# A change to a kernel

A Trainium2 kernel in raw Bass. Each change is traced through the code before it is run; then its result is given, and at the end why.

## The inputs

From the reference program:

~~~python
kernel_name = 'mk_cond_resid_d1_seqx_r4_ac04f9'
~~~

The reference program's inputs, by name, type and shape:

~~~text
x: float32 [32, 64, 1024]
cond_512: float32 [32, 128]
L0_cond_weights: float32 [4, 64, 64, 3]
L0_cond_biases: float32 [4, 64]
L0_cond_mod_w: float32 [4, 64, 128]
L0_cond_mod_b: float32 [4, 64]
~~~

## The kernel

This version passes the check below.

~~~python
from contextlib import ExitStack
import concourse.bass as bass
from concourse import mybir
F32 = mybir.dt.float32
F32R = mybir.dt.float32r
ACT = mybir.ActivationFunctionType
ALU = mybir.AluOpType
AX_X = mybir.AxisListType.X
P = 128
PASSES = ((0, 0), (0, 1), (1, 0))
BLUR = (1, 3, 3, 1)
BLURS = (1, 6, 15, 20, 15, 6, 1)
V_S0, V_A0, V_B0, V_E1, V_E2, V_D3, V_C, V_SB1, V_SB2, NVEC = range(10)
def modulated_conv_kernel(nc, x, cond, weights, biases, mod_w, mod_b, out):
    B, C, L = x.shape
    LAYERS, _, _, K = weights.shape
    STYLE = cond.shape[1]
    PAIRS = B // 2
    HALF = L // 2
    SCALE2 = 1.0 / (C * K * K)
    SCALE = float(SCALE2 ** 0.5)
    EPS = 1e-8
    BP = B + 2
    XW = L + 12
    NXS = HALF + 6
    NJ = (HALF + 4) // 2
    NM = HALF - 2
    NR, NA, NF, NH = 3, 2, 5, 7
    EDGE = 3
    ctx = ExitStack()
    with ctx:
        def sb(name, shape, dt=F32):
            return ctx.enter_context(nc.sbuf_tensor(name, shape, dt))
        def ps(name, shape):
            return ctx.enter_context(nc.psum_tensor(name, shape, F32))
        def sem(name):
            return ctx.enter_context(nc.semaphore(name))
        def per_slot(make, name, *a):
            return [make(f"{name}{s}", *a) for s in range(2)]
        ident = sb("ident", [P, P])
        wn = sb("wn", [C, LAYERS, C, K])
        mwn = sb("mwn", [P, 2, STYLE])
        cn = sb("cn", [B, STYLE])
        bn = sb("bn", [LAYERS, 2, C])
        biases2 = sb("biases2", [P, 2, LAYERS])
        mbias, bias = biases2[:, 0], biases2[:, 1]
        mwT = sb("mwT", [P, LAYERS, 2, C])
        cT = sb("cT", [P, B])
        style = sb("style", [P, LAYERS, B])
        style2 = sb("style2", [P, LAYERS, B])
        wsq = sb("wsq", [C, LAYERS, C, K])
        wsum = sb("wsum", [C, LAYERS, C])
        wsumT = sb("wsumT", [C, LAYERS, 2, C])
        dt_ = sb("dt_", [P, LAYERS, B])
        dq = sb("dq", [P, LAYERS, B])
        dr = sb("dr", [P, LAYERS, B])
        da = sb("da", [P, LAYERS, B])
        dm = sb("dm", [P, LAYERS, B])
        vec = sb("vec", [P, NVEC, BP])
        coef = sb("coef", [C, len(BLURS) + len(BLUR), 1])
        prod = sb("prod", [C, K, len(BLURS), C])
        blur1 = sb("blur1", [C, 2 * NF, C])
        blur = sb("blur", [C, 2, 6, C])
        F_st = sb("F_st", [P, NF, C])
        V_st = sb("V_st", [P, 2, P])
        V_hl = sb("V_hl", [P, 2, 2, P], F32R)
        G_mv = sb("G_mv", [P, NA, C])
        w0T = sb("w0T", [P, K, C])
        w0_st = sb("w0_st", [P, 2, P])
        sqrt_warm = sb("sqrt_warm", [P, 1])
        w0_hl = sb("w0_hl", [P, 2, 2, P], F32R)
        y_st = sb("y_st", [C, 6, C])
        z_st = sb("z_st", [P, 3, P])
        o_st = sb("o_st", [P, 3, C])
        xe = sb("xe", [C, 2, B, 8])
        xse = sb("xse", [C, 2, B, 8])
        x0e = sb("x0e", [C, 2, B, 7])
        ye = sb("ye", [P, 2, B, 6])
        ze = sb("ze", [P, 2, B, 5])
        yc = sb("yc", [P, B])
        zc = sb("zc", [P, B])
        oe = sb("oe", [C, B, 2, EDGE])
        xin = [per_slot(sb, f"xin{par}_", [P, XW]) for par in range(2)]
        xs = per_slot(sb, "xs", [P, 2, NXS], F32R)
        xr = [per_slot(sb, f"xr{par}_", [C, L]) for par in range(2)]
        x0f = per_slot(sb, "x0f", [P, 2, NJ])
        x0 = per_slot(sb, "x0", [P, 2, 2 * NJ], F32R)
        A_sb = sb("A_sb", [P, 2, NA, 2, C], F32R)
        R_sb = per_slot(sb, "R_sb", [P, NR, C])
        H_hl = sb("H_hl", [P, 2, NH, C], F32R)
        H_st = per_slot(sb, "H_st", [P, 2, NH + 1, C], F32R)
        ot = per_slot(sb, "ot", [C, L])
        p_l0 = per_slot(ps, "p_l0", [P, 2, 512])
        p_out = per_slot(ps, "p_out", [P, 512])
        p_R = ps("p_R", [P, 512])
        p_H = ps("p_H", [P, 512])
        padded = sem("padded")
        zeroed = sem("zeroed")
        ident_made = sem("ident_made")
        w_loaded = sem("w_loaded")
        mw_loaded = sem("mw_loaded")
        cond_loaded = sem("cond_loaded")
        b_loaded = sem("b_loaded")
        e_loaded = sem("e_loaded")
        x_loaded = [per_slot(sem, f"x_loaded{par}_") for par in range(2)]
        put = {n: sem(f"put_{n}") for n in ("styleT", "w0T", "w2T", "wsumT", "style", "demod", "GT", "FT", "oT",
                                            "x0e", "ye", "ze", "oe", "zc", "oc")}
        coef_made = sem("coef_made")
        blur_step = sem("blur_step")
        blurred = {n: sem(f"blurred_{n}") for n in ("1_twice", "3", "1")}
        copied = {n: sem(f"copied_{n}") for n in ("styleT", "w0_st", "w0T", "wsumT", "V_st", "w0h", "G_mv", "F_st", "Vh", "w2T", "o_st")}
        made = {n: sem(f"made_{n}") for n in ("wsum", "style2", "dt", "s0", "vec", "V", "w0l", "y_st",
                                              "zc", "xse", "x0e", "ye", "ze", "yc", "c", "oe")}
        dve_step = sem("dve_step")
        act_step = sem("act_step")
        sqrt_done = sem("sqrt_done")
        xh_made = per_slot(sem, "xh_made")
        xl_made = per_slot(sem, "xl_made")
        xr_made = per_slot(sem, "xr_made")
        l0_done = per_slot(sem, "l0_done")
        x0_evac = per_slot(sem, "x0_evac")
        x0h_made = per_slot(sem, "x0h_made")
        x0l_made = per_slot(sem, "x0l_made")
        Ah_made = per_slot(sem, "Ah_made")
        Al_made = per_slot(sem, "Al_made")
        R_done = sem("R_done")
        R_evac = per_slot(sem, "R_evac")
        H_done = sem("H_done")
        Hh_made = sem("Hh_made")
        Hl_made = sem("Hl_made")
        H_placed = per_slot(sem, "H_placed")
        main_done = per_slot(sem, "main_done")
        out_made = per_slot(sem, "out_made")
        edge_put = per_slot(sem, "edge_put")
        stored = per_slot(sem, "stored")
        def wait(eng, s, value):
            if not isinstance(value, int) or value > 0:
                eng.wait_ge(s, value)
        def col(v, n, lo=0, hi=P):
            return vec[lo:hi, v, bass.ds(n, 1)]
        block = ctx.enter_context(nc.Block())
        @block.gpsimd
        def _(pool):
            pool.memset(ident[:], 0.0).then_inc(zeroed, 1)
            pool.wait_ge(zeroed, 1)
            pool.affine_select(out=ident[:], in_=ident[:], compare_op=ALU.not_equal, fill=1.0, base=0,
                               pattern=[[-1, P]], channel_multiplier=1).then_inc(ident_made, 1)
            for j, v in enumerate(BLURS + BLUR):
                pool.memset(coef[:, j], float(v)).then_inc(coef_made, 1)
            for t in (blur1, blur, z_st, xe, x0e, ye, ze):
                pool.memset(t[:], 0.0).then_inc(zeroed, 1)
            count = 8
            for s in range(2):
                for rows, block in ((slice(0, C), NH), (slice(C, P), 0)):
                    pool.wait_ge(zeroed, count)
                    pool.memset(H_st[s][rows, :, block, :].bitcast(F32), 0.0).then_inc(zeroed, 1)
                    count += 1
            pool.wait_ge(zeroed, count)
            pool.wait_ge(w_loaded, 16)
            pool.wait_ge(coef_made, len(BLURS + BLUR))
            n_step = 0
            for dst, layer, j0, n, name in ((blur1[:], 1, 0, len(BLURS), "1_twice"),
                                            (blur[:, 1], 3, len(BLURS), len(BLUR), "3"),
                                            (blur[:, 0], 1, len(BLURS), len(BLUR), "1")):
                for k in range(K):
                    pool.tensor_tensor(prod[:, k, 0:n], wn[:, layer, :, k].unsqueeze(1).to_broadcast([C, n, C]),
                                       coef[:, j0:j0 + n].to_broadcast([C, n, C]), ALU.mult).then_inc(blur_step, 1)
                    n_step += 1
                for k in range(K):
                    pool.wait_ge(blur_step, n_step)
                    pool.tensor_tensor(dst[:, k:k + n], dst[:, k:k + n], prod[:, k, 0:n], ALU.add)\
                        .then_inc(blurred[name] if k == K - 1 else blur_step, 1)
                    n_step += k < K - 1
                pool.wait_ge(blurred[name], 1)
                if name == "1_twice":
                    pool.wait_ge(made["s0"], 1)
                    pool.wait_ge(e_loaded, 32)
                    for side in range(2):
                        pool.tensor_tensor(xse[:, side], xe[:, side],
                                           vec[0:C, V_S0, 0:B].unsqueeze(2).to_broadcast([C, B, 8]), ALU.mult)\
                            .then_inc(made["xse"], 1)
            pool.wait_ge(made["oe"], 1)
            def put_edges(p):
                for s in range(2):
                    wait(pool, stored[s], 16 * p)
                    n = p * 2 + s
                    pool.tensor_copy(ot[s][:, 0:EDGE], oe[:, bass.ds(n, 1), 0, :].rearrange("c a n -> c (a n)"))\
                        .then_inc(edge_put[s], 1)
                    pool.tensor_copy(ot[s][:, L - EDGE:L], oe[:, bass.ds(n, 1), 1, :].rearrange("c a n -> c (a n)"))\
                        .then_inc(edge_put[s], 1)
            put_edges(0)
            with pool.Fori(1, PAIRS) as p:
                put_edges(p)
        @block.sync
        def _(sp):
            sp.dma_start(mwn[:], mod_w.rearrange("(t l) c s -> (l c) t s", t=2)).then_inc(mw_loaded, 16)
            sp.dma_start(cn[:], cond).then_inc(cond_loaded, 16)
            sp.dma_start(wn[:], weights.rearrange("l o i k -> o l i k")).then_inc(w_loaded, 16)
            sp.dma_start(bn[:, 0, :], mod_b).then_inc(b_loaded, 16)
            sp.dma_start(bn[:, 1, :], biases).then_inc(b_loaded, 16)
            def load(s, p, par):
                n = p * 2 + s
                wait(sp, xl_made[s], p - 1)
                wait(sp, xr_made[s], p - 1)
                src = x[bass.ds(n, 1), :, :].rearrange("a c l -> (a c) l")
                sp.dma_start(xin[par][s][0:C, 2:2 + L], src).then_inc(x_loaded[par][s], 16)
                sp.dma_start(xin[par][s][C:P, 1:1 + L], src).then_inc(x_loaded[par][s], 16)
            def place_H(p):
                wait(sp, Hl_made, p + 1)
                wait(sp, main_done[1], p)
                sp.dma_start(H_st[1][0:C, :, 0:NH, :].bitcast(F32), H_hl[C:P].bitcast(F32)).then_inc(H_placed[1], 16)
                sp.dma_start(H_st[1][C:P, :, 1:NH + 1, :].bitcast(F32), H_hl[C:P].bitcast(F32)).then_inc(H_placed[1], 16)
            def store(s, p):
                n = p * 2 + s
                wait(sp, out_made[s], 2 * (p + 1))
                wait(sp, edge_put[s], 2 * (p + 1))
                dst = out[bass.ds(n, 1), :, :].rearrange("a c l -> (a c) l")
                sp.dma_start(dst, ot[s][:]).then_inc(stored[s], 16)
            sp.wait_ge(padded, 8)
            load(0, 0, 0)
            load(1, 0, 0)
            load(0, 1, 1)
            load(1, 1, 1)
            sp.wait_ge(zeroed, 5)
            sp.dma_start(xe[:, 0, :, 1:8], x[:, :, 0:7].rearrange("b c n -> c b n")).then_inc(e_loaded, 16)
            sp.dma_start(xe[:, 1, :, 0:7], x[:, :, L - 7:L].rearrange("b c n -> c b n")).then_inc(e_loaded, 16)
            place_H(0)
            def turn(p, par):
                load(0, p + 2, par)
                store(0, p)
                load(1, p + 2, par)
                place_H(p + 1)
                store(1, p)
            load(0, 2, 0)
            load(1, 2, 0)
            place_H(1)
            store(0, 0)
            store(1, 0)
            turn(1, 1)
            with sp.Fori(1, PAIRS // 2 - 1) as i:
                turn(i * 2, 0)
                turn(i * 2 + 1, 1)
            p = PAIRS - 2
            store(0, p)
            place_H(p + 1)
            store(1, p)
            for s in range(2):
                store(s, PAIRS - 1)
            for s in range(2):
                sp.wait_ge(stored[s], 16 * PAIRS)
        @block.tensor
        def _(pe):
            pe.wait_ge(ident_made, 1)
            pe.wait_ge(mw_loaded, 16)
            pe.wait_ge(cond_loaded, 16)
            for t in range(2):
                pe.transpose(p_l0[0][:, 0, t * P:(t + 1) * P], mwn[:, t, :], ident[:])
            pe.transpose(p_l0[0][:, 0, 2 * P:2 * P + B], cn[:], ident[0:B, 0:B]).then_inc(put["styleT"], 1)
            pe.wait_ge(w_loaded, 16)
            def taps_transposed(l, c0):
                for k in range(K):
                    for h in range(2):
                        ins = pe.matmul(p_out[0][h * C:(h + 1) * C, c0 + k * C:c0 + (k + 1) * C], wn[:, l, :, k],
                                        ident[0:C, 0:C], start=True, stop=True)
                return ins
            taps_transposed(0, 0).then_inc(put["w0T"], 1)
            pe.wait_ge(copied["styleT"], 1)
            for l in range(LAYERS):
                ins = pe.matmul(p_l0[0][:, 1, l * B:(l + 1) * B], mwT[:, l].rearrange("p a c -> p (a c)"), cT[:],
                                start=True, stop=True)
            pe.wait_ge(b_loaded, 32)
            for j in range(2):
                b0 = LAYERS * B + j * LAYERS
                for h in range(2):
                    ins = pe.matmul(p_l0[0][h * C:(h + 1) * C, 1, b0:b0 + LAYERS], bn[:, j, :],
                                    ident[0:LAYERS, 0:LAYERS], start=True, stop=True)
            ins.then_inc(put["style"], 1)
            pe.wait_ge(made["wsum"], 1)
            for l in range(LAYERS):
                ins = pe.transpose(p_l0[1][0:C, 0, l * C:(l + 1) * C], wsum[:, l, :], ident[0:C, 0:C])
            ins.then_inc(put["wsumT"], 1)
            pe.wait_ge(zeroed, 2)
            for h, block, k in ((0, 0, 2), (1, 0, None), (0, 1, 0), (1, 1, 1)):
                c0 = block * C
                ins = pe.matmul(p_out[1][h * C:(h + 1) * C, c0:c0 + C], wn[:, 3, :, 0 if k is None else k],
                                blur1[:, 2 * NF - 1] if k is None else ident[0:C, 0:C], start=True, stop=True)
            ins.then_inc(put["GT"], 1)
            pe.wait_ge(copied["wsumT"], 1)
            pe.wait_ge(made["style2"], 1)
            for l in range(LAYERS):
                ins = pe.matmul(p_l0[1][:, 1, l * B:(l + 1) * B], wsumT[:, l].rearrange("p a c -> p (a c)"),
                                style2[0:C, l, :], start=True, stop=True)
            ins.then_inc(put["demod"], 1)
            def compose_R(p):
                for s in range(2):
                    wait(pe, Al_made[s], p + 1)
                    wait(pe, R_evac[s], p)
                for q, (a, b) in enumerate(PASSES):
                    for st in range(2):
                        ins = pe.matmul(p_R[:, st * 2 * C:(st + NA) * 2 * C], V_hl[:, a, st, :],
                                        A_sb[:, b].rearrange("p a s c -> p (a s c)"),
                                        start=(q == 0 and st == 0), stop=(q == 2 and st == 1),
                                        skip_group_check=True)
                ins.then_inc(R_done, 1)
            def compose_H(p):
                wait(pe, Hl_made, p)
                wait(pe, R_evac[0], p + 1)
                wait(pe, R_evac[1], p + 1)
                for c in range(NF):
                    for s in range(2):
                        ins = pe.matmul(p_H[s * C:(s + 1) * C, c * C:(c + NR) * C], F_st[:, c, :],
                                        R_sb[s][:].rearrange("p a c -> p (a c)"), start=(c == 0), stop=(c == NF - 1),
                                        skip_group_check=True)
                ins.then_inc(H_done, 1)
            def layer0(s, p):
                wait(pe, xl_made[s], p + 1)
                wait(pe, x0_evac[s], p)
                for bank in range(2):
                    for q, (a, b) in enumerate(PASSES):
                        for st in range(2):
                            e0 = bank * NJ + st
                            ins = pe.matmul(p_l0[s][:, bank, 0:NJ], w0_hl[:, a, st, :], xs[s][:, b, e0:e0 + NJ],
                                            start=(q == 0 and st == 0), stop=(q == 2 and st == 1))
                ins.then_inc(l0_done[s], 1)
            def main(s, p):
                if s == 0:
                    wait(pe, H_placed[0], 2 * (p + 1))
                else:
                    wait(pe, H_placed[1], 32 * (p + 1))
                wait(pe, x0l_made[s], p + 1)
                wait(pe, out_made[s], 2 * p)
                for q, (a, b) in enumerate(PASSES):
                    for t in range(4):
                        blk = NH - 1 - 2 * t
                        ins = pe.matmul(p_out[s][:, 0:NM],
                                        H_st[s][:, a, blk:blk + 2, :].rearrange("p a c -> p (a c)"),
                                        x0[s][:, b, t:t + NM], start=(q == 0 and t == 0), stop=(q == 2 and t == 3))
                ins.then_inc(main_done[s], 1)
            pe.wait_ge(made["w0l"], 1)
            pe.wait_ge(made["style2"], 1)
            pe.wait_ge(copied["styleT"], 1)
            layer0(0, 0)
            pe.wait_ge(made["dt"], 1)
            layer0(1, 0)
            pe.wait_ge(blurred["1_twice"], 1)
            for m in range(NF):
                ins = pe.transpose(p_H[:, m * C:(m + 1) * C],
                                   blur1[:, 2 * m:2 * m + 2, :].rearrange("p t i -> p (t i)"), ident[0:C, 0:C])
            ins.then_inc(put["FT"], 1)
            pe.wait_ge(copied["w0T"], 1)
            taps_transposed(2, K * C).then_inc(put["w2T"], 1)
            pe.wait_ge(made["V"], 1)
            compose_R(0)
            pe.wait_ge(copied["w2T"], 1)
            pe.wait_ge(made["yc"], 1)
            for k in range(3):
                ins = pe.matmul(p_out[0][:, 0:B], z_st[:, k, :], yc[:], start=(k == 0), stop=(k == 2))
            ins.then_inc(put["zc"], 1)
            pe.wait_ge(copied["F_st"], 1)
            compose_H(0)
            pe.wait_ge(blurred["3"], 1)
            pe.wait_ge(copied["G_mv"], 1)
            for m in range(3):
                ins = pe.transpose(p_out[1][:, (NA + m) * C:(NA + m + 1) * C],
                                   blur[:, 1, 2 * m:2 * m + 2, :].rearrange("p t i -> p (t i)"), ident[0:C, 0:C])
            ins.then_inc(put["oT"], 1)
            compose_R(1)
            pe.wait_ge(made["zc"], 1)
            pe.wait_ge(copied["o_st"], 1)
            for k in range(3):
                ins = pe.matmul(p_out[1][0:C, 0:B], o_st[:, k, :], zc[:], start=(k == 0), stop=(k == 2))
            ins.then_inc(put["oc"], 1)
            layer0(0, 1)
            pe.wait_ge(zeroed, 12)
            p_e = p_l0[1][:, 0]
            def edge_x0():
                pe.wait_ge(made["xse"], 2)
                pe.wait_ge(x0_evac[1], 1)
                for k in range(K):
                    for side in range(2):
                        ins = pe.matmul(p_e[side * C:(side + 1) * C, 0:B * 6], w0T[0:C, k, :],
                                        xse[:, side, :, k:k + 6], start=(k == 0), stop=(k == K - 1),
                                        skip_group_check=True)
                ins.then_inc(put["x0e"], 1)
            def edge_y():
                pe.wait_ge(made["x0e"], 1)
                pe.wait_ge(made["y_st"], 1)
                for k in range(K):
                    c = 4 - 2 * k
                    ins = pe.matmul(p_e[:, 0:2 * B * 5], y_st[:, c:c + 2, :].rearrange("p a c -> p (a c)"),
                                    x0e[:, :, :, k:k + 5], start=(k == 0), stop=(k == K - 1))
                ins.then_inc(put["ye"], 1)
            def edge_z():
                pe.wait_ge(made["ye"], 1)
                pe.wait_ge(Hl_made, 2)
                for k in range(3):
                    ins = pe.matmul(p_H[:, 0:2 * B * 4], z_st[:, k, :], ye[:, :, :, k:k + 4],
                                    start=(k == 0), stop=(k == 2))
                ins.then_inc(put["ze"], 1)
            def edge_out():
                pe.wait_ge(made["ze"], 1)
                for k in range(3):
                    for side in range(2):
                        ins = pe.matmul(p_H[side * C:(side + 1) * C, 0:B * EDGE], o_st[:, k, :],
                                        ze[:, side, :, k:k + EDGE], start=(k == 0), stop=(k == 2),
                                        skip_group_check=True)
                ins.then_inc(put["oe"], 1)
            def turn(p):
                main(0, p)
                compose_R(p + 1)
                layer0(0, p + 1)
                compose_H(p + 1)
                main(1, p)
                layer0(1, p + 1)
            edge_x0()
            main(0, 0)
            edge_y()
            compose_H(1)
            pe.wait_ge(made["c"], 1)
            main(1, 0)
            edge_z()
            layer0(1, 1)
            edge_out()
            with pe.Fori(1, PAIRS - 1) as p:
                turn(p)
            main(0, PAIRS - 1)
            main(1, PAIRS - 1)
        @block.scalar
        def _(act):
            def copy(o, a, signal=act_step):
                act.activation(o, a, ACT.Copy).then_inc(signal, 1)
            act.wait_ge(padded, 1)
            act.activation(sqrt_warm[:], xin[0][0][:, 0:1], ACT.Sqrt)
            act.wait_ge(put["styleT"], 1)
            copy(cT[:], p_l0[0][:, 0, 2 * P:2 * P + B])
            for h in range(2):
                copy(mwT[:, :, h, :], p_l0[0][:, 0, 0:2 * P].rearrange("p (l c) -> p l c", c=C),
                     copied["styleT"] if h else act_step)
            act.wait_ge(padded, 9)
            act.wait_ge(put["w0T"], 1)
            wT = p_out[0][:, 0:3 * C].rearrange("p (k c) -> p k c", c=C)
            copy(w0_st[0:C, 0, 0:C], wT[0:C, 0])
            copy(w0_st[C:P, 0, 0:C], wT[C:P, 1])
            copy(w0_st[C:P, 0, C:P], wT[C:P, 0])
            copy(w0_st[0:C, 1, 0:C], wT[0:C, 2])
            copy(w0_st[0:C, 1, C:P], wT[0:C, 1])
            copy(w0_st[C:P, 1, C:P], wT[C:P, 2], copied["w0_st"])
            act.wait_ge(copied["w0_st"], 1)
            copy(w0_hl[:, 0], w0_st[:], copied["w0h"])
            copy(w0T[:], wT, copied["w0T"])
            act.wait_ge(put["wsumT"], 1)
            for h in range(2):
                copy(wsumT[:, :, h, :], p_l0[1][0:C, 0, 0:LAYERS * C].rearrange("p (l c) -> p l c", c=C),
                     copied["wsumT"] if h else act_step)
            def split_x(s, p, par, use):
                wait(act, x_loaded[par][s], 32 * (use + 1))
                wait(act, l0_done[s], p)
                act.activation(xs[s][:, 0, 0:NXS - 1], xin[par][s][:, 0:2 * NXS - 2:2], ACT.Copy,
                               scale=col(V_S0, p * 2 + s)).then_inc(xh_made[s], 1)
            def make_A(s, p):
                wait(act, R_done, p)
                act.activation(A_sb[:, 0, :, s], G_mv[:], ACT.Copy, scale=col(V_E2, p * 2 + s)).then_inc(Ah_made[s], 1)
            def evac_R(s, p):
                wait(act, R_done, p + 1)
                wait(act, H_done, p)
                act.activation(R_sb[s][:], p_R[:, 0:NR * 2 * C].rearrange("p (a s c) -> p a s c", s=2, c=C)[:, :, s],
                               ACT.Copy, scale=col(V_E1, p * 2 + s)).then_inc(R_evac[s], 1)
            def evac_x0(s, p):
                wait(act, l0_done[s], p + 1)
                wait(act, x0l_made[s], p)
                n = p * 2 + s
                act.activation(x0f[s][:], p_l0[s][:, :, 0:NJ], ACT.Identity, scale=col(V_A0, n),
                               bias=col(V_B0, n)).then_inc(x0_evac[s], 1)
            def evac_H(p):
                wait(act, H_done, p + 1)
                wait(act, H_placed[0], 2 * p)
                wait(act, H_placed[1], 32 * p)
                act.activation(H_hl[:, 0], p_H[:, 0:NH * C].rearrange("p (a c) -> p a c", c=C), ACT.Copy)\
                   .then_inc(Hh_made, 1)
            def residual(s, p, par):
                wait(act, out_made[s], 2 * (p - 1))
                act.activation(xr[par][s][:], xin[par][s][0:C, 2:2 + L], ACT.Identity, bias=col(V_C, p * 2 + s, 0, C))\
                   .then_inc(xr_made[s], 1)
            act.wait_ge(made["s0"], 1)
            split_x(0, 0, 0, 0)
            split_x(1, 0, 0, 0)
            act.wait_ge(put["GT"], 1)
            copy(G_mv[:], p_out[1][:, 0:NA * C].rearrange("p (a c) -> p a c", c=C), copied["G_mv"])
            act.wait_ge(w_loaded, 16)
            act.wait_ge(padded, 11)
            V = [wn[:, 2, :, K - 1 - b] for b in range(K)]
            copy(V_st[0:C, 0, 0:C], V[0])
            copy(V_st[C:P, 0, 0:C], V[1])
            copy(V_st[C:P, 0, C:P], V[0])
            copy(V_st[0:C, 1, 0:C], V[2])
            copy(V_st[0:C, 1, C:P], V[1])
            copy(V_st[C:P, 1, C:P], V[2], copied["V_st"])
            act.wait_ge(made["dt"], 1)
            act.activation(dq[:], dt_[:], ACT.Sqrt).then_inc(sqrt_done, 1)
            act.wait_ge(copied["V_st"], 1)
            copy(V_hl[:, 0], V_st[:], copied["Vh"])
            act.wait_ge(made["vec"], 1)
            act.wait_ge(copied["G_mv"], 1)
            make_A(0, 0)
            make_A(1, 0)
            evac_x0(0, 0)
            act.wait_ge(put["FT"], 1)
            act.activation(F_st[:], p_H[:, 0:NF * C].rearrange("p (a c) -> p a c", c=C), ACT.Copy,
                           scale=1.0 / 32).then_inc(copied["F_st"], 1)
            act.wait_ge(zeroed, 4)
            act.wait_ge(put["w2T"], 1)
            w2T = p_out[0][:, 3 * C:6 * C].rearrange("p (k c) -> p k c", c=C)
            copy(z_st[C:P, 0, 0:C], w2T[C:P, 0])
            copy(z_st[0:C, 1, 0:C], w2T[0:C, 1])
            copy(z_st[0:C, 1, C:P], w2T[0:C, 0])
            copy(z_st[C:P, 1, 0:C], w2T[C:P, 2])
            copy(z_st[C:P, 1, C:P], w2T[C:P, 1])
            copy(z_st[0:C, 2, C:P], w2T[0:C, 2], copied["w2T"])
            evac_R(0, 0)
            evac_R(1, 0)
            make_A(0, 1)
            make_A(1, 1)
            evac_x0(1, 0)
            split_x(0, 1, 1, 0)
            evac_H(0)
            act.wait_ge(put["oT"], 1)
            act.activation(o_st[:], p_out[1][:, NA * C:(NA + 3) * C].rearrange("p (a c) -> p a c", c=C), ACT.Copy,
                           scale=0.125).then_inc(copied["o_st"], 1)
            evac_R(0, 1)
            evac_R(1, 1)
            make_A(0, 2)
            make_A(1, 2)
            evac_x0(0, 1)
            split_x(1, 1, 1, 0)
            act.wait_ge(made["c"], 1)
            residual(0, 0, 0)
            residual(1, 0, 0)
            evac_H(1)
            residual(0, 1, 1)
            residual(1, 1, 1)
            evac_x0(1, 1)
            def turn(p, par, use):
                split_x(0, p + 1, 1 - par, use)
                evac_R(0, p + 1)
                evac_R(1, p + 1)
                make_A(0, p + 2)
                make_A(1, p + 2)
                evac_x0(0, p + 1)
                split_x(1, p + 1, 1 - par, use)
                residual(0, p + 1, 1 - par)
                evac_H(p + 1)
                residual(1, p + 1, 1 - par)
                evac_x0(1, p + 1)
            with act.Fori(0, PAIRS // 2 - 1) as i:
                turn(i * 2 + 1, 1, i + 1)
                turn(i * 2 + 2, 0, i + 1)
        @block.vector
        def _(dve):
            n_step = [0]
            def step(ins, name=None):
                if name:
                    ins.then_inc(made[name], 1)
                    last[0] = (made[name], 1)
                else:
                    n_step[0] += 1
                    ins.then_inc(dve_step, 1)
                    last[0] = (dve_step, n_step[0])
            last = [None]
            def then():
                dve.wait_ge(*last[0])
            def tt(o, a, b, op, name=None):
                step(dve.tensor_tensor(o, a, b, op), name)
            def ts(o, a, s1, s2=None, op0=ALU.mult, op1=ALU.bypass, name=None):
                if s2 is None:
                    step(dve.tensor_scalar(o, a, s1, None, op0), name)
                else:
                    step(dve.tensor_scalar(o, a, s1, s2, op0, op1), name)
            def stt(o, a, s1, b, op0, op1, name=None):
                step(dve.scalar_tensor_tensor(out=o, in0=a, scalar=s1, in1=b, op0=op0, op1=op1), name)
            for par in range(2):
                for s in range(2):
                    dve.memset(xin[par][s][:, 0:2], 0.0).then_inc(padded, 1)
                    dve.memset(xin[par][s][:, L:XW], 0.0).then_inc(padded, 1)
            for t in (w0_st, vec, V_st):
                dve.memset(t[:], 0.0).then_inc(padded, 1)
            dve.wait_ge(w_loaded, 16)
            tt(wsq[:], wn[:], wn[:], ALU.mult)
            then()
            step(dve.tensor_reduce(wsum[:], wsq[:], AX_X, ALU.add), "wsum")
            dve.wait_ge(put["style"], 1)
            dve.wait_ge(padded, 10)
            ts(biases2[:].rearrange("p j l -> p (j l)"), p_l0[0][:, 1, LAYERS * B:LAYERS * (B + 2)], 1.0)
            then()
            tt(style[:], p_l0[0][:, 1, 0:LAYERS * B].rearrange("p (l b) -> p l b", b=B),
               mbias.unsqueeze(2).to_broadcast([P, LAYERS, B]), ALU.add)
            then()
            ts(vec[:, V_S0, 0:B], style[:, 0, :], 1.0, name="s0")
            tt(style2[:], style[:], style[:], ALU.mult, "style2")
            def make_A(s, p):
                wait(dve, Ah_made[s], p + 1)
                dve.scalar_tensor_tensor(out=A_sb[:, 1, :, s], in0=G_mv[:], scalar=col(V_E2, p * 2 + s),
                                         in1=A_sb[:, 0, :, s].bitcast(F32), op0=ALU.mult, op1=ALU.subtract)\
                    .then_inc(Al_made[s], 1)
            def split_x(s, p, par):
                wait(dve, xh_made[s], p + 1)
                dve.scalar_tensor_tensor(out=xs[s][:, 1, 0:NXS - 1], in0=xin[par][s][:, 0:2 * NXS - 2:2],
                                         scalar=col(V_S0, p * 2 + s), in1=xs[s][:, 0, 0:NXS - 1].bitcast(F32),
                                         op0=ALU.mult, op1=ALU.subtract).then_inc(xl_made[s], 1)
            def split_x0(s, p):
                wait(dve, x0_evac[s], p + 1)
                wait(dve, main_done[s], p)
                src = x0f[s][:].rearrange("p a j -> p (a j)")
                dve.tensor_copy(x0[s][:, 0, :], src).then_inc(x0h_made[s], 1)
                dve.wait_ge(x0h_made[s], p + 1)
                dve.tensor_tensor(x0[s][:, 1, :], src, x0[s][:, 0, :].bitcast(F32), ALU.subtract)\
                    .then_inc(x0l_made[s], 1)
            def evac_H(p):
                wait(dve, Hh_made, p + 1)
                dve.tensor_tensor(H_hl[:, 1], p_H[:, 0:NH * C].rearrange("p (a c) -> p a c", c=C),
                                  H_hl[:, 0].bitcast(F32), ALU.subtract).then_inc(Hl_made, 1)
                dve.wait_ge(Hl_made, p + 1)
                wait(dve, main_done[0], p)
                for h in range(2):
                    dve.tensor_copy(H_st[0][h * C:(h + 1) * C, :, h:h + NH, :], H_hl[0:C].bitcast(F32))\
                       .then_inc(H_placed[0], 1)
            def finish(s, p, par):
                wait(dve, main_done[s], p + 1)
                wait(dve, xr_made[s], p + 1)
                wait(dve, stored[s], 16 * p)
                n = p * 2 + s
                k = NM - 1
                for h, (m0, c0) in enumerate(((1, EDGE + 1), (0, EDGE))):
                    cols = slice(c0, c0 + 2 * k - 1, 2)
                    dve.scalar_tensor_tensor(out=ot[s][:, cols], in0=p_out[s][h * C:(h + 1) * C, m0:m0 + k],
                                             scalar=col(V_D3, n, h * C, (h + 1) * C), in1=xr[par][s][:, cols],
                                             op0=ALU.mult, op1=ALU.add).then_inc(out_made[s], 1)
            dve.wait_ge(copied["w0h"], 1)
            tt(w0_hl[:, 1], w0_st[:], w0_hl[:, 0].bitcast(F32), ALU.subtract, "w0l")
            split_x(0, 0, 0)
            dve.wait_ge(put["demod"], 1)
            ts(dt_[:], p_l0[1][:, 1, 0:LAYERS * B].rearrange("p (l b) -> p l b", b=B), SCALE2, EPS,
               ALU.mult, ALU.add, "dt")
            split_x(1, 0, 0)
            dve.wait_ge(sqrt_done, 1)
            step(dve.reciprocal(dr[:], dq[:]))
            then()
            tt(da[:], dr[:], dr[:], ALU.mult)
            then()
            tt(da[:], da[:], dt_[:], ALU.mult)
            then()
            ts(da[:], da[:], -0.5 * SCALE, 1.5 * SCALE, ALU.mult, ALU.add)
            then()
            tt(dm[:], dr[:], da[:], ALU.mult)
            then()
            tt(vec[:, V_E2, 0:B], style[:, 3, :], dm[:, 2, :], ALU.mult)
            tt(vec[:, V_E1, 0:B], style[:, 2, :], style[:, 1, :], ALU.mult)
            tt(vec[:, V_A0, 0:B], dm[:, 1, :], dm[:, 0, :], ALU.mult)
            ts(vec[:, V_B0, 0:B], dm[:, 1, :], bias[:, 0:1], name="vec")
            dve.wait_ge(copied["Vh"], 1)
            tt(V_hl[:, 1], V_st[:], V_hl[:, 0].bitcast(F32), ALU.subtract, "V")
            make_A(0, 0)
            make_A(1, 0)
            ts(vec[:, V_D3, 0:B], dm[:, 3, :], 1.0)
            ts(vec[:, V_SB1, 0:B], style[:, 2, :], bias[:, 1:2])
            ts(vec[:, V_SB2, 0:B], style[:, 3, :], bias[:, 2:3])
            then()
            ts(yc[:], vec[:, V_SB1, 0:B], 2.0, name="yc")
            split_x0(0, 0)
            make_A(0, 1)
            make_A(1, 1)
            split_x0(1, 0)
            def bc(v, rows, width):
                return vec[rows, v, 0:B].unsqueeze(2).to_broadcast([rows.stop - rows.start, B, width])
            lo, all_ = slice(0, C), slice(0, P)
            split_x(0, 1, 1)
            dve.wait_ge(put["zc"], 1)
            tt(zc[:], p_out[0][:, 0:B], vec[:, V_E2, 0:B], ALU.mult)
            then()
            tt(zc[:], zc[:], vec[:, V_SB2, 0:B], ALU.add, "zc")
            evac_H(0)
            dve.wait_ge(put["oc"], 1)
            tt(vec[0:C, V_C, 0:B], p_out[1][0:C, 0:B], vec[0:C, V_D3, 0:B], ALU.mult)
            then()
            ts(vec[0:C, V_C, 0:B], vec[0:C, V_C, 0:B], bias[0:C, 3:4], op0=ALU.add, name="c")
            dve.wait_ge(blurred["1"], 1)
            ts(y_st[:], blur[:, 0], 0.25, name="y_st")
            dve.wait_ge(zeroed, 8)
            def edge(dst, src, rows, width, scale, offset, name, times=1.0):
                d = [dst[:, side, :, 1 - side:1 - side + width] for side in range(2)]
                for side in range(2):
                    tt(d[side], src(side, width), bc(scale, rows, width), ALU.mult)
                then()
                for side in range(2):
                    stt(d[side], bc(offset, rows, width), times, d[side], ALU.mult, ALU.add,
                        name if side and name else None)
            def one_after_the_other(bank):
                return lambda side, width: bank[:, side * B * width:(side + 1) * B * width]\
                    .rearrange("p (b n) -> p b n", n=width)
            def one_below_the_other(bank):
                return lambda side, width: bank[side * C:(side + 1) * C, 0:B * width]\
                    .rearrange("p (b n) -> p b n", n=width)
            p_e = p_l0[1][:, 0]
            def edge_x0():
                dve.wait_ge(put["x0e"], 1)
                edge(x0e, one_below_the_other(p_e), lo, 6, V_A0, V_B0, "x0e")
            def edge_y():
                dve.wait_ge(put["ye"], 1)
                edge(ye, one_after_the_other(p_e), all_, 5, V_E1, V_SB1, None, 2.0)
                then()
                stt(ye[0:C, 0, :, 1], vec[0:C, V_SB1, 0:B], -0.25, ye[0:C, 0, :, 1], ALU.mult, ALU.add)
                stt(ye[C:P, 1, :, 4], vec[C:P, V_SB1, 0:B], -0.25, ye[C:P, 1, :, 4], ALU.mult, ALU.add, "ye")
            def edge_z():
                dve.wait_ge(put["ze"], 1)
                edge(ze, one_after_the_other(p_H), all_, 4, V_E2, V_SB2, "ze")
            def edge_out():
                dve.wait_ge(put["oe"], 1)
                for op in range(3):
                    for side in range(2):
                        d = oe[:, :, side, :]
                        if op == 0:
                            tt(d, one_below_the_other(p_H)(side, EDGE), bc(V_D3, lo, EDGE), ALU.mult)
                        elif op == 1:
                            ts(d, d, bias[0:C, 3:4], op0=ALU.add)
                        else:
                            first = 4 if side else 1
                            tt(d, d, xe[:, side, :, first:first + EDGE], ALU.add, "oe" if side else None)
                    if op < 2:
                        then()
            def turn(p, par):
                split_x(0, p + 1, 1 - par)
                finish(0, p, par)
                make_A(0, p + 2)
                make_A(1, p + 2)
                split_x(1, p + 1, 1 - par)
                split_x0(0, p + 1)
                evac_H(p + 1)
                finish(1, p, par)
                split_x0(1, p + 1)
            edge_x0()
            make_A(0, 2)
            make_A(1, 2)
            split_x(1, 1, 1)
            finish(0, 0, 0)
            edge_y()
            evac_H(1)
            split_x0(0, 1)
            finish(1, 0, 0)
            edge_z()
            edge_out()
            split_x0(1, 1)
            with dve.Fori(0, PAIRS // 2 - 1) as i:
                turn(i * 2 + 1, 1)
                turn(i * 2 + 2, 0)
            finish(0, PAIRS - 1, 1)
            finish(1, PAIRS - 1, 1)
_INS = ["x", "cond_512", "L0_cond_weights", "L0_cond_biases", "L0_cond_mod_w", "L0_cond_mod_b"]
def kernel(**inputs):
    import numpy as _np
    import concourse.bacc as _bacc
    from concourse import mybir as _mybir
    from concourse.bass_utils import run_bass_kernel_spmd as _run
    nc = _bacc.Bacc("TRN2", target_bir_lowering=False, num_devices=1)
    arrays, args = {}, []
    for name in _INS:
        a = _np.ascontiguousarray(inputs[name])
        arrays[f"in_{name}_dram"] = a
        args.append(nc.dram_tensor(f"in_{name}_dram", a.shape, _mybir.dt.from_np(a.dtype), kind="ExternalInput").ap())
    shape = inputs["x"].shape
    args.append(nc.dram_tensor("out_0_dram", shape, _mybir.dt.float32, kind="ExternalOutput").ap())
    modulated_conv_kernel(nc, *args)
    r = _run(nc, [arrays], core_ids=[0])
    return r.results[0]["out_0_dram"]
~~~

## The check

Each version is built for the chip and then run in the instruction-level simulator with its race detector on. The run must end, and the outputs must be finite and agree with the reference within bounds. A version can fail by a data race, a semaphore race, a deadlock, NaN or inf, wrong values, a read of memory that it has not written, or a refusal by the build. The simulator fills memory that was never written with NaN and refuses most reads of bytes that still belong to an earlier tile.

## Change 1, to the kernel above

~~~diff
--- before.py
+++ after.py
@@ -100,10 +100,11 @@
         w_loaded = sem("w_loaded")
         mw_loaded = sem("mw_loaded")
         cond_loaded = sem("cond_loaded")
+        mb_loaded = sem("mb_loaded")
         b_loaded = sem("b_loaded")
         e_loaded = sem("e_loaded")
         x_loaded = [per_slot(sem, f"x_loaded{par}_") for par in range(2)]
-        put = {n: sem(f"put_{n}") for n in ("styleT", "w0T", "w2T", "wsumT", "style", "demod", "GT", "FT", "oT",
+        put = {n: sem(f"put_{n}") for n in ("styleT", "w0T", "w2T", "wsumT", "mbias", "bias", "style", "demod", "GT", "FT", "oT",
                                             "x0e", "ye", "ze", "oe", "zc", "oc")}
         coef_made = sem("coef_made")
         blur_step = sem("blur_step")
@@ -193,11 +194,10 @@
                 put_edges(p)
         @block.sync
         def _(sp):
+            sp.dma_start(wn[:], weights.rearrange("l o i k -> o l i k")).then_inc(w_loaded, 16)
             sp.dma_start(mwn[:], mod_w.rearrange("(t l) c s -> (l c) t s", t=2)).then_inc(mw_loaded, 16)
             sp.dma_start(cn[:], cond).then_inc(cond_loaded, 16)
-            sp.dma_start(wn[:], weights.rearrange("l o i k -> o l i k")).then_inc(w_loaded, 16)
-            sp.dma_start(bn[:, 0, :], mod_b).then_inc(b_loaded, 16)
-            sp.dma_start(bn[:, 1, :], biases).then_inc(b_loaded, 16)
+            sp.dma_start(bn[:, 0, :], mod_b).then_inc(mb_loaded, 16)
             def load(s, p, par):
                 n = p * 2 + s
                 wait(sp, xl_made[s], p - 1)
@@ -218,6 +218,7 @@
                 sp.dma_start(dst, ot[s][:]).then_inc(stored[s], 16)
             sp.wait_ge(padded, 8)
             load(0, 0, 0)
+            sp.dma_start(bn[:, 1, :], biases).then_inc(b_loaded, 16)
             load(1, 0, 0)
             load(0, 1, 1)
             load(1, 1, 1)
@@ -250,35 +251,36 @@
                 sp.wait_ge(stored[s], 16 * PAIRS)
         @block.tensor
         def _(pe):
-            pe.wait_ge(ident_made, 1)
-            pe.wait_ge(mw_loaded, 16)
-            pe.wait_ge(cond_loaded, 16)
-            for t in range(2):
-                pe.transpose(p_l0[0][:, 0, t * P:(t + 1) * P], mwn[:, t, :], ident[:])
-            pe.transpose(p_l0[0][:, 0, 2 * P:2 * P + B], cn[:], ident[0:B, 0:B]).then_inc(put["styleT"], 1)
-            pe.wait_ge(w_loaded, 16)
             def taps_transposed(l, c0):
                 for k in range(K):
                     for h in range(2):
                         ins = pe.matmul(p_out[0][h * C:(h + 1) * C, c0 + k * C:c0 + (k + 1) * C], wn[:, l, :, k],
                                         ident[0:C, 0:C], start=True, stop=True)
                 return ins
+            def biases_down(j, bank):
+                for h in range(2):
+                    ins = pe.matmul(bank[h * C:(h + 1) * C, 0:LAYERS], bn[:, j, :], ident[0:LAYERS, 0:LAYERS],
+                                    start=True, stop=True)
+                return ins
+            pe.wait_ge(ident_made, 1)
+            pe.wait_ge(w_loaded, 16)
             taps_transposed(0, 0).then_inc(put["w0T"], 1)
+            pe.wait_ge(mw_loaded, 16)
+            pe.wait_ge(cond_loaded, 16)
+            for t in range(2):
+                pe.transpose(p_l0[0][:, 0, t * P:(t + 1) * P], mwn[:, t, :], ident[:])
+            pe.transpose(p_l0[0][:, 0, 2 * P:2 * P + B], cn[:], ident[0:B, 0:B]).then_inc(put["styleT"], 1)
+            pe.wait_ge(made["wsum"], 1)
+            for l in range(LAYERS):
+                ins = pe.transpose(p_l0[1][0:C, 0, l * C:(l + 1) * C], wsum[:, l, :], ident[0:C, 0:C])
+            ins.then_inc(put["wsumT"], 1)
+            pe.wait_ge(mb_loaded, 16)
+            biases_down(0, p_R).then_inc(put["mbias"], 1)
             pe.wait_ge(copied["styleT"], 1)
             for l in range(LAYERS):
                 ins = pe.matmul(p_l0[0][:, 1, l * B:(l + 1) * B], mwT[:, l].rearrange("p a c -> p (a c)"), cT[:],
                                 start=True, stop=True)
-            pe.wait_ge(b_loaded, 32)
-            for j in range(2):
-                b0 = LAYERS * B + j * LAYERS
-                for h in range(2):
-                    ins = pe.matmul(p_l0[0][h * C:(h + 1) * C, 1, b0:b0 + LAYERS], bn[:, j, :],
-                                    ident[0:LAYERS, 0:LAYERS], start=True, stop=True)
             ins.then_inc(put["style"], 1)
-            pe.wait_ge(made["wsum"], 1)
-            for l in range(LAYERS):
-                ins = pe.transpose(p_l0[1][0:C, 0, l * C:(l + 1) * C], wsum[:, l, :], ident[0:C, 0:C])
-            ins.then_inc(put["wsumT"], 1)
             pe.wait_ge(zeroed, 2)
             for h, block, k in ((0, 0, 2), (1, 0, None), (0, 1, 0), (1, 1, 1)):
                 c0 = block * C
@@ -291,6 +293,8 @@
                 ins = pe.matmul(p_l0[1][:, 1, l * B:(l + 1) * B], wsumT[:, l].rearrange("p a c -> p (a c)"),
                                 style2[0:C, l, :], start=True, stop=True)
             ins.then_inc(put["demod"], 1)
+            pe.wait_ge(b_loaded, 16)
+            biases_down(1, p_H).then_inc(put["bias"], 1)
             def compose_R(p):
                 for s in range(2):
                     wait(pe, Al_made[s], p + 1)
@@ -342,6 +346,7 @@
             layer0(0, 0)
             pe.wait_ge(made["dt"], 1)
             layer0(1, 0)
+            pe.wait_ge(made["vec"], 1)
             pe.wait_ge(blurred["1_twice"], 1)
             for m in range(NF):
                 ins = pe.transpose(p_H[:, m * C:(m + 1) * C],
@@ -436,6 +441,10 @@
             for h in range(2):
                 copy(mwT[:, :, h, :], p_l0[0][:, 0, 0:2 * P].rearrange("p (l c) -> p l c", c=C),
                      copied["styleT"] if h else act_step)
+            act.wait_ge(put["wsumT"], 1)
+            for h in range(2):
+                copy(wsumT[:, :, h, :], p_l0[1][0:C, 0, 0:LAYERS * C].rearrange("p (l c) -> p l c", c=C),
+                     copied["wsumT"] if h else act_step)
             act.wait_ge(padded, 9)
             act.wait_ge(put["w0T"], 1)
             wT = p_out[0][:, 0:3 * C].rearrange("p (k c) -> p k c", c=C)
@@ -448,10 +457,6 @@
             act.wait_ge(copied["w0_st"], 1)
             copy(w0_hl[:, 0], w0_st[:], copied["w0h"])
             copy(w0T[:], wT, copied["w0T"])
-            act.wait_ge(put["wsumT"], 1)
-            for h in range(2):
-                copy(wsumT[:, :, h, :], p_l0[1][0:C, 0, 0:LAYERS * C].rearrange("p (l c) -> p l c", c=C),
-                     copied["wsumT"] if h else act_step)
             def split_x(s, p, par, use):
                 wait(act, x_loaded[par][s], 32 * (use + 1))
                 wait(act, l0_done[s], p)
@@ -587,10 +592,11 @@
             tt(wsq[:], wn[:], wn[:], ALU.mult)
             then()
             step(dve.tensor_reduce(wsum[:], wsq[:], AX_X, ALU.add), "wsum")
+            dve.wait_ge(put["mbias"], 1)
+            ts(mbias, p_R[:, 0:LAYERS], 1.0)
+            then()
             dve.wait_ge(put["style"], 1)
             dve.wait_ge(padded, 10)
-            ts(biases2[:].rearrange("p j l -> p (j l)"), p_l0[0][:, 1, LAYERS * B:LAYERS * (B + 2)], 1.0)
-            then()
             tt(style[:], p_l0[0][:, 1, 0:LAYERS * B].rearrange("p (l b) -> p l b", b=B),
                mbias.unsqueeze(2).to_broadcast([P, LAYERS, B]), ALU.add)
             then()
@@ -640,6 +646,8 @@
             dve.wait_ge(put["demod"], 1)
             ts(dt_[:], p_l0[1][:, 1, 0:LAYERS * B].rearrange("p (l b) -> p l b", b=B), SCALE2, EPS,
                ALU.mult, ALU.add, "dt")
+            dve.wait_ge(put["bias"], 1)
+            ts(bias, p_H[:, 0:LAYERS], 1.0)
             split_x(1, 0, 0)
             dve.wait_ge(sqrt_done, 1)
             step(dve.reciprocal(dr[:], dq[:]))
@@ -666,6 +674,10 @@
             then()
             ts(yc[:], vec[:, V_SB1, 0:B], 2.0, name="yc")
             split_x0(0, 0)
+            dve.wait_ge(put["zc"], 1)
+            tt(zc[:], p_out[0][:, 0:B], vec[:, V_E2, 0:B], ALU.mult)
+            then()
+            tt(zc[:], zc[:], vec[:, V_SB2, 0:B], ALU.add, "zc")
             make_A(0, 1)
             make_A(1, 1)
             split_x0(1, 0)
@@ -673,10 +685,6 @@
                 return vec[rows, v, 0:B].unsqueeze(2).to_broadcast([rows.stop - rows.start, B, width])
             lo, all_ = slice(0, C), slice(0, P)
             split_x(0, 1, 1)
-            dve.wait_ge(put["zc"], 1)
-            tt(zc[:], p_out[0][:, 0:B], vec[:, V_E2, 0:B], ALU.mult)
-            then()
-            tt(zc[:], zc[:], vec[:, V_SB2, 0:B], ALU.add, "zc")
             evac_H(0)
             dve.wait_ge(put["oc"], 1)
             tt(vec[0:C, V_C, 0:B], p_out[1][0:C, 0:B], vec[0:C, V_D3, 0:B], ALU.mult)
@@ -742,8 +750,8 @@
             split_x(1, 1, 1)
             finish(0, 0, 0)
             edge_y()
+            split_x0(0, 1)
             evac_H(1)
-            split_x0(0, 1)
             finish(1, 0, 0)
             edge_z()
             edge_out()
~~~

### Trace

1. The diff, in order.
   - Semaphores: `mb_loaded`, `put["mbias"]` and `put["bias"]` are new.
   - SP: the `wn` load goes first. `bn[:, 0]` signals `mb_loaded`. `bn[:, 1]` signals `b_loaded` and is issued after `load(0, 0, 0)`.
   - PE prologue: order becomes w0T, styleT, wsumT, mbias (into `p_R`), style, GT, demod, bias (into `p_H`). `b_loaded` is waited at 16.
   - PE: `made["vec"]` is waited before the FT transposes.
   - ACT: the `wsumT` copies move ahead of the w0 copies.
   - DVE: `mbias` is copied from `p_R`, `bias` from `p_H`; `zc` moves before `make_A(0, 1)`; `split_x0(0, 1)` moves before `evac_H(1)`.

2. SP counts. `mb_loaded` gets one DMA, so 16, and PE waits 16. `b_loaded` gets one DMA, so 16, and PE waits 16; the old 32 is gone and no other line waits on it. The Trainium skill (DMA page) says only the full 16 means all data landed, and that two in-flight DMAs on one semaphore blur intermediate values. Here each semaphore has one DMA, so neither wait can pass early. The two DMAs write disjoint halves of `bn`, and `biases_down(0, ...)` reads only `bn[:, 0, :]` while the second may still be in flight. No overlap.

3. Can the late `b_loaded` DMA be stuck? It follows `sp.wait_ge(padded, 8)`, fed by eight unconditional DVE memsets, and `load(0, 0, 0)`, whose waits have value -1 and are skipped. It is issued.

4. PE prologue, w0T first. It reads `wn` after `w_loaded` 16 and `ident` after `ident_made`. It writes `p_out[0]` columns 0:192, which nothing used before. ACT reads them after `put["w0T"]`. Next, styleT writes `p_l0[0]` bank 0 after `mw_loaded` and `cond_loaded`. These close.

5. wsumT. PE waits `made["wsum"]`; DVE reaches it after memsets, `w_loaded` and its own `then()`. PE writes `p_l0[1]` bank 0. ACT, after `cT` and `mwT`, waits `put["wsumT"]`. Does PE need any later ACT work before that put? It has waited only for loads and `wsum`, so no cycle. ACT then signals `copied["styleT"]` even before its wsumT wait, so PE's wait on it closes too.

6. mbias. PE writes `p_R` partitions 0:64 and 64:128, columns 0:4, both with `start=True`, so all 128 partitions are written. DVE waits `put["mbias"]`, attached to the last matmul; the Trainium skill (tensor engine page) says matmuls complete in program order, so the first half is covered. `ts(mbias, p_R[:, 0:LAYERS], 1.0)` gives a [128, 4] copy, PSUM to SBUF, legal on VectorE. The following `then()` waits its `dve_step` before `style` reads `mbias`. The layout [P, LAYERS] matches the old flattened half: `biases2[:, 0]`.

7. Does `compose_R(0)` overwrite `p_R` while DVE reads it? PE first waits `made["V"]` and both `Al_made` at 1. Those come later on DVE than the waited mbias copy. Stale written-bits at columns 0:4: `compose_R` begins with `start=True`, which clears the whole bank on all four quadrants. Columns 256:384 begin clear on the `st=1` matmul as well. Closed.

8. style. The matmuls write `p_l0[0]` bank 1 columns 0:4B, after `copied["styleT"]`; `put["style"]` now rides on the last style matmul, as `ins` is reassigned in that loop. DVE reads only those columns. `layer0(0, 0)` later rewrites both banks of `p_l0[0]`: bank 0 behind `copied["styleT"]`, bank 1 behind `made["style2"]`, which follows the style read and its `then()`.

9. GT and demod. GT needs `zeroed` 2 (ident, then blur1), and writes `p_out[1]`. Demod needs `copied["wsumT"]` and `style2`. DVE reaches `style2` from `put["mbias"]`, `put["style"]`, and `padded` 10 (8 plus `w0_st` plus `vec`). None requires demod. `layer0(1, 0)` overwrites `p_l0[1]`: bank 0 was read before `copied["wsumT"]`, bank 1 before `made["dt"]`; PE waits both.

10. bias. PE waits `b_loaded` 16, writes `p_H` columns 0:4 on both halves. `p_H` is unused until then. DVE order is `put["demod"]`, dt, `put["bias"]`, copy, `split_x(1, 0, 0)`, reciprocal, `then()`. The copy calls `step`, so `n_step` rises, and the `then()` after the reciprocal waits a count that includes it. First reader of `bias` is `ts(vec[:, V_B0, 0:B], dm[:, 1, :], bias[:, 0:1], name="vec")`, after several such waits. Later readers with `bias[:, 1:2]`, `2:3`, `3:4` come after that. No unwaited same-engine read remains, which matters because the Trainium skill (vector engine page) warns that the drain does not protect one.

11. Does the FT transpose into `p_H` race the bias read? The added `pe.wait_ge(made["vec"], 1)` stands between. The DVE copy completed before the post-reciprocal `then()` and so before `vec`. ACT's read of `p_H` for `F_st` waits `put["FT"]`, so ACT and DVE do not share the bank at one time.

12. Does this wait close a cycle? `vec` needs `sqrt_done`. After the `wsumT` and w0 copies, ACT before its sqrt needs: `made["s0"]`, x loads, `put["GT"]`, `w_loaded` 16, `padded` 11, `made["dt"]`. DVE after `style2` and before `vec` needs `w0h`, `xh_made[0]`, `put["demod"]`, `put["bias"]`, `xh_made[1]`. PE has issued GT, demod and bias well before FT; `layer0(0, 0)` needs `w0l` and `xl_made[0]`; `layer0(1, 0)` needs dt and `xl_made[1]`. Nothing in the list needs FT or w2T. No cycle.

13. ACT reordering. w0 copies now follow wsumT copies. DVE's `copied["w0h"]` wait comes after style2, and PE's put of wsumT needs no w0 copy. `taps_transposed(2, K * C)` into `p_out[0]` still waits `copied["w0T"]`. Closed.

14. zc moved. DVE waits `put["zc"]` after `split_x0(0, 0)`. PE reaches it through FT, w2T, `V`, `compose_R(0)` with Al at 1 each, `copied["w2T"]`, `made["yc"]`. ACT's `copied["w2T"]` needs `make_A(0, 0)`, `evac_x0(0, 0)`, FT, `zeroed` 4 and w2T. DVE has already made V, both first A lows and yc. The second A lows and `split_x0(1, 0)` now come later; does anything before `put["zc"]` need them? `compose_R(0)` asks for 1, not 2. No. Operands: `V_E2` precedes `vec`, `V_SB2` precedes the `then()` before yc, `p_out[0][:, 0:B]` is one PSUM input. The second zc op follows `then()`. `main(0, 0)` overwrites `p_out[0]` only after PE passed `made["zc"]`.

15. After zc, `compose_R(1)` waits Al at 2 and R_evac at 1. ACT gives R_evac 1 and Ah 2 after R_done 1, then DVE gives Al 2. ACT's `evac_x0(1, 0)` precedes DVE's `split_x0(1, 0)`. Progress holds.

16. `split_x0(0, 1)` before `evac_H(1)`. It needs `x0_evac[0]` 2 and `main_done[0]` 1. PE did `layer0(0, 1)` and `main(0, 0)` already. ACT's `evac_x0(0, 1)` stands before its `evac_H(1)` and needs `x0l_made[0]` 1, given earlier. Does it need DVE's `evac_H(1)`? ACT between needs only `made["c"]` and `out_made` 0. PE `compose_H(1)` needs `Hl_made` 1 and R_evac 2. So `Hh_made` 2 arrives, then `Hl_made` 2, which edge_z awaits. Writing `x0[0]` is safe since main(0,0) has read it. Loop trips p = 1 through the last keep their counts: each semaphore has the same total.

17. Weighing. No fault survives. The riskiest new access is the DVE read of `p_H` for `bias` beside the FT transposes; `pe.wait_ge(made["vec"], 1)` closes it. The `p_R` borrowing is closed by `Al_made` and `made["V"]`. The forecast is a pass.

Verdict before the run: it passes the check (chance of passing: 93 in 100).

### Result

The version passed the check.

## Why change 1 passed

A near version failed with a semaphore race:

~~~text
SemaphoreRace: PE (I-364) waits for semaphore $106 b_loaded >= 16, which can be met by SP (I-173) (incremented it to 16) and also by SP (I-177) (incremented it to 32): on hardware the wait may pass after either.
~~~

From that version to this one:

~~~diff
--- before.py
+++ after.py
@@ -101,4 +101,5 @@
         mw_loaded = sem("mw_loaded")
         cond_loaded = sem("cond_loaded")
+        mb_loaded = sem("mb_loaded")
         b_loaded = sem("b_loaded")
         e_loaded = sem("e_loaded")
@@ -197,5 +198,5 @@
             sp.dma_start(mwn[:], mod_w.rearrange("(t l) c s -> (l c) t s", t=2)).then_inc(mw_loaded, 16)
             sp.dma_start(cn[:], cond).then_inc(cond_loaded, 16)
-            sp.dma_start(bn[:, 0, :], mod_b).then_inc(b_loaded, 16)
+            sp.dma_start(bn[:, 0, :], mod_b).then_inc(mb_loaded, 16)
             def load(s, p, par):
                 n = p * 2 + s
@@ -274,5 +275,5 @@
                 ins = pe.transpose(p_l0[1][0:C, 0, l * C:(l + 1) * C], wsum[:, l, :], ident[0:C, 0:C])
             ins.then_inc(put["wsumT"], 1)
-            pe.wait_ge(b_loaded, 16)
+            pe.wait_ge(mb_loaded, 16)
             biases_down(0, p_R).then_inc(put["mbias"], 1)
             pe.wait_ge(copied["styleT"], 1)
@@ -293,5 +294,5 @@
                                 style2[0:C, l, :], start=True, stop=True)
             ins.then_inc(put["demod"], 1)
-            pe.wait_ge(b_loaded, 32)
+            pe.wait_ge(b_loaded, 16)
             biases_down(1, p_H).then_inc(put["bias"], 1)
             def compose_R(p):
~~~

The change splits one bias load stage into two. `biases_down(0, p_R)` now reads `bn[:, 0, :]` early, while the DMA into `bn[:, 1, :]` may still be in flight. The line that keeps this right is `sp.dma_start(bn[:, 0, :], mod_b).then_inc(mb_loaded, 16)`, paired with `pe.wait_ge(mb_loaded, 16)`.

In the near version both bias DMAs raised `b_loaded`, and PE waited for it at 16 and then at 32. The message says PE (I-364) waiting for 16 can be met by SP (I-173) or by SP (I-177). That wait is the one before `biases_down(0, p_R)`, since it is the only wait on `b_loaded` written as 16 in the near version.

The rule comes from the message, and the DMA page of the Trainium skill agrees. A DMA runs on up to 16 engines that finish independently, so with two DMAs in flight on one semaphore, 16 does not prove that the first has landed. The kernel before the change used one semaphore safely because its single wait was for 32, the full total.

The borrowed PSUM banks are held too. `compose_R(0)` waits `made["V"]` and `Al_made`, after the `mbias` copy. The FT transposes into `p_H` wait `made["vec"]`, after the `then()` that covers the `bias` copy.

The trace in hindsight. The forecast was right. Step 2 decided it, with one DMA per semaphore, and steps 7 and 11 closed the PSUM reuse.

Step 5 is false in "It has waited only for loads and `wsum`": PE has also waited `ident_made` at 1.

Step 16 is false in "ACT between needs only `made["c"]` and `out_made` 0". `split_x(1, 1, 1, 0)` also waits `x_loaded[1][1]` at 32 and `l0_done[1]` at 1, and the `out_made` value is -2 for `residual(0, 0, 0)` and `residual(1, 0, 0)`, which is skipped.

Step 16 is also false in "each semaphore has the same total": `b_loaded` falls from 32 to 16 and `dve_step` gains one. The loop counts are unchanged.

None of these alters the outcome. The pass settles in the simulator the doubts about cycles and bank reuse; a chip run is not run.

To carry over. When one wait for the full total of two DMAs is split into an earlier wait for the first alone, check that a second DMA whose increments are ordered neither after that wait nor after the first DMA's increments has its own semaphore. Check also that any PSUM bank borrowed for the early result is read before its next writer.
